# A change to a kernel

A Trainium2 kernel in raw Bass. Each change is traced through the code before it is run; then its result is given, and at the end why.

## The inputs

From the reference program:

~~~python
kernel_name = 'mk_sandwich_d1_jaxref_r4_1a8b54'
~~~

The reference program's inputs, by name, type and shape:

~~~text
L0_attn_x: float32 [16, 1024, 256]
L0_attn_w_in: float32 [256, 1024]
L0_attn_conv_w: float32 [512, 1, 4]
L0_attn_conv_b: float32 [512]
L0_attn_w_xproj: float32 [512, 32]
L0_attn_w_dt: float32 [512, 512]
L0_attn_b_dt: float32 [512]
L0_attn_A_log: float32 [512, 16]
L0_attn_D: float32 [512]
L0_attn_w_out: float32 [512, 256]
L0_attn_ln_g: float32 [256]
L0_attn_ln_b: float32 [256]
L0_ffn_Win: float32 [256, 64]
L0_ffn_bin_: float32 [64]
L0_ffn_W1: float32 [64, 16]
L0_ffn_b1: float32 [64, 16]
L0_ffn_W2: float32 [64, 16]
L0_ffn_b2: float32 [64]
L0_ffn_Wout: float32 [64, 256]
L0_ffn_bout: float32 [256]
~~~

## The kernel

This version passes the check below. Parts that the changes do not touch are left out, as marked.

~~~python
from contextlib import ExitStack
import concourse.bass as bass
from concourse import mybir
F32 = mybir.dt.float32
ALU = mybir.AluOpType
ACT = mybir.ActivationFunctionType
P = 128
B, L, DM = 16, 1024, 256
DI, NS, TAPS = 512, 16, 4
KM, KD = DM // P, DI // P
TT, TC = 256, 512
SUB = TT // P
TILES = B * L // TT
HALF = 8
SLOTS = HALF * KD
M, INNER = 64, 16
HH = INNER // 2
EPS = 1e-5
EXP_CAP = 2.0 ** 60
RING = 8
PAIR = 2
ROWS = 4
DT_AT = (0, 1, 4, 5, 6, 7, 8, 9, 10, 11, 11, 12, 12, 13, 14, 14)
BC_AT = (2, 2, 3, 3)
XH_AT = (15, 15, 16, 16, 18, 19, 20, 21)
CONV_AT = (20, 20, 21, 22, 22, 23, 23, 24, 24, 25, 26, 26, 27, 28, 28, 29)
Z_AT = (25, 27, 29, 30)
PROJ_AT = (15, 16, 17, 17, 18, 18, 19, 19)
LAG_B, LAG_SCAN, LAG_POST, LAG_FFN, LAG_STORE = 1, 3, 5, 6, 7
def at(slots, s):
    return [j for j, slot in enumerate(slots) if slot == s]
def bass_mamba_mlp_sandwich(nc, x, w_in, conv_w, conv_b, w_xproj, w_dt, b_dt, A_log, D, w_out,
                            ln_g, ln_b, Win, bin_, W1, b1, W2, b2, Wout, bout, out):
    with ExitStack() as ctx:
        def sb(name, *shape):
            return ctx.enter_context(nc.sbuf_tensor(name, list(shape), F32))
        def sem(name):
            return ctx.enter_context(nc.semaphore(name))
        b_rows = nc.dram_tensor("b_rows", [TILES, NS, TT], F32).ap()
        gates = nc.dram_tensor("gates", [TILES, P, SUB * DI], F32).ap()
        w_in_sb = sb("w_in_sb", P, KM, 2 * DI)
        w_dt_sb = sb("w_dt_sb", P, KD, DI)
        w_x_sb = sb("w_x_sb", P, KD, 2 * NS)
# ... lines 44 to 51 left out
        d_sb = sb("d_sb", P, KD)
        g_sb = sb("g_sb", P, KM)
        beta_sb = sb("beta_sb", P, KM)
        win_sb = sb("win_sb", P, KM, 2 * M)
        bin_sb = sb("bin_sb", P, 1)
        w1_sb = sb("w1_sb", P, HH)
        b1_sb = sb("b1_sb", P, HH)
        b1f = sb("b1f", P, HH)
        w2_sb = sb("w2_sb", P, HH)
        w2_diag = sb("w2_diag", P, HH, M)
        b2_sb = sb("b2_sb", M, 1)
        wout_sb = sb("wout_sb", M + 1, DM)
# ... lines 64 to 72 left out
        xn = sb("xn", P, SUB, DM)
        xnT = sb("xnT", P, KM, TT)
        xraw = sb("xraw", P, KD, TAPS - 1 + TT)
        tails = sb("tails", P, 5, KD, TAPS - 1)
# ... lines 77 to 100 left out
        x1 = sb("x1", P, 2, SUB, DM)
        x1_stats = sb("x1_stats", P, SUB, 6)
        x1_mv = sb("x1_mv", P, SUB, 2)
        x1_std = sb("x1_std", P, 2, SUB)
        x1n = sb("x1n", P, SUB, DM)
        x1nT = sb("x1nT", P, KM, TT)
        hid = sb("hid", P, 2, TT)
        gT = sb("gT", M + 1, TT)
        f_stats = sb("f_stats", P, SUB, 6)
        f_mv = sb("f_mv", P, SUB, 2)
        f_std = sb("f_std", P, 2, SUB)
        f_shift = sb("f_shift", P, SUB)
        fo = sb("fo", P, SUB, DM)
        x2 = sb("x2", P, SUB, DM)
        def bank(name):
            return ctx.enter_context(nc.psum_tensor(name, [P, 512], F32))
        hT_bank = [bank("hT0"), bank("hT1")]
        lo_bank, hi_bank = bank("lo_bank"), bank("hi_bank")
        mix0, mix1 = bank("mix0"), bank("mix1")
        post_bank, ffn_bank = bank("post_bank"), bank("ffn_bank")
        weights_in = sem("weights_in")
        waits_taken = sem("waits_taken")
# ... lines 123 to 185 left out
        x1_step = sem("x1_step")
        x1_rstd = sem("x1_rstd")
        x1n_ready = sem("x1n_ready")
        x1T_done = sem("x1T_done")
        x1nT_ready = sem("x1nT_ready")
        s_done = sem("s_done")
        hid_ready = sem("hid_ready")
        hid_used = sem("hid_used")
        gT_ready = sem("gT_ready")
        f_done = sem("f_done")
        f_step = sem("f_step")
        f_rstd = sem("f_rstd")
        f_shifted = sem("f_shifted")
        fo_ready = sem("fo_ready")
        x2_ready = sem("x2_ready")
        out_stored = sem("out_stored")
        def wait(eng, s, value):
            if not isinstance(value, int) or value > 0:
                eng.wait_ge(s, value)
        def take_waits(pool):
            pool.sem_inc(waits_taken, 1)
# ... lines 207 to 212 left out
        def over_iterations(eng, body):
            for lo, hi in zip(edges, edges[1:]):
                stages = {
                    "next_x": lo + 1 < TILES,
                    "prep_a": 0 <= lo < TILES,
                    "prep_b": LAG_B <= lo < TILES + LAG_B,
                    "scan": LAG_SCAN <= lo < TILES + LAG_SCAN,
                    "before": LAG_SCAN < lo < TILES + LAG_SCAN,
                    "drain": lo == TILES + LAG_SCAN,
                    "post": LAG_POST <= lo < TILES + LAG_POST,
                    "ffn": LAG_FFN <= lo < TILES + LAG_FFN,
                    "store": LAG_STORE <= lo,
                }
# ... lines 226 to 230 left out
        def adds(s, stages, i, before):
            return (stages["scan"] and (i > 0 or stages["before"])) or (stages["drain"] and i == 0)
# ... lines 233 to 299 left out
        def _(pool):
# ... lines 301 to 314 left out
            def body(it, st):
                tile_x, tile_a, tile_b, half = it + 1, it, it - LAG_B, it - LAG_SCAN
                tile_p, tile_f, tile_o = it - LAG_POST, it - LAG_FFN, it - LAG_STORE
                for s in range(SLOTS):
                    i, d = s // KD, s % KD
                    if st["store"] and s == 3:
                        pool.wait_ge(fo_ready, tile_o + 1)
                        wait(pool, out_stored, 16 * tile_o)
                        take_waits(pool)
                        pool.tensor_tensor(x2[:, :, :], x1[:, tile_o % 2, :, :], fo[:, :, :], ALU.add).then_inc(x2_ready, 1)
                    if st["next_x"] and s == 12:
                        pool.wait_ge(x_step, tile_x + 1)
                        v = x_norm[:, tile_x % 8, 2:6]
# ... lines 328 to 333 left out
                        pool.tensor_copy(xraw[:, :, 0:TAPS - 1], tails[:, tile_a % 4, :, :]).then_inc(head_ready, 1)
                    if st["prep_a"] and s == 27:
                        pool.wait_ge(xraw_ready, 2 * tile_a + 2)
                        pool.wait_ge(head_ready, tile_a + 1)
                        take_waits(pool)
                        pool.tensor_copy(tails[:, tile_a % 4 + 1, :, :], xraw[:, :, TT:TT + TAPS - 1]).then_inc(tail_saved, 1)
                    if st["prep_b"] and s in (18, 23):
                        q = (s == 23)
                        pool.wait_ge(dt_ready, 2 * tile_b + 1 + q)
                        pool.wait_ge(xb_ready, tile_b + 1)
                        if q == 0:
                            if st["scan"]:
                                wait(pool, inp_ready, (tile_b - 2) // 2 * (2 * SLOTS))
                        t0 = (tile_b % 2) * TT
                        take_waits(pool)
                        pool.tensor_tensor(u_sb[:, tile_b // 2 % 2, 2 * q:2 * q + 2, bass.ds(t0, TT)],
                                           dt_sb[:, tile_b // 2 % 2, 2 * q:2 * q + 2, bass.ds(t0, TT)],
                                           xb[:, 2 * q:2 * q + 2, :], ALU.mult).then_inc(u_ready, 1)
                    if st["post"] and s == 10:
                        pool.wait_ge(gate_in, 16 * tile_p + 16)
                        pool.wait_ge(acc_done, ((tile_p // 2) * NS + NS - 1) * 4 + (tile_p % 2) * SUB + SUB)
                        wait(pool, ygT_done, 2 * tile_p)
                        take_waits(pool)
                        pool.tensor_tensor(yg[:, :, :], acc[:, bass.ds((tile_p % 4) * SUB, SUB), :],
                                           gate_r[:, :, :], ALU.mult).then_inc(yg_ready, 1)
                    if st["post"] and s == 26:
                        pool.wait_ge(r_step, 2 * tile_p + 2)
                        pool.tensor_tensor(r_std[:, 1, :], r_std[:, 0, :], minus_half[:, 0:SUB], ALU.pow).then_inc(r_rstd, 1)
                    if st["post"] and s == 28:
                        pool.wait_ge(rn_ready, tile_p + 1)
                        pool.wait_ge(xr_in, 16 * tile_p + 16)
                        wait(pool, x2_ready, tile_p - 1)
                        take_waits(pool)
                        pool.tensor_tensor(x1[:, tile_p % 2, :, :], xr[:, :, :], rn[:, :, :], ALU.add).then_inc(x1_ready, 1)
                    if st["post"] and s == 31:
                        pool.wait_ge(x1_step, tile_p + 1)
                        pool.tensor_tensor(x1_std[:, 1, :], x1_std[:, 0, :], minus_half[:, 0:SUB], ALU.pow).then_inc(x1_rstd, 1)
                    if st["ffn"] and s == 21:
                        pool.wait_ge(f_step, tile_f + 1)
                        pool.tensor_tensor(f_std[:, 1, :], f_std[:, 0, :], minus_half[:, 0:SUB], ALU.pow).then_inc(f_rstd, 1)
                    if st["scan"]:
# ... lines 375 to 387 left out
        def _(act):
# ... lines 389 to 391 left out
            def body(it, st):
                tile_x, tile_a, tile_b, half = it + 1, it, it - LAG_B, it - LAG_SCAN
                tile_p, tile_f, tile_o = it - LAG_POST, it - LAG_FFN, it - LAG_STORE
                for s in range(SLOTS):
                    i, d = s // KD, s % KD
                    if st["scan"]:
# ... lines 398 to 403 left out
                        else:
                            wait(act, state_saved, half * HALF + i + 1 - NS)
                            act.activation(inp[:, pair, 1, 0:1], state[:, chunk % 2, (half * HALF + i) % NS, d:d + 1],
                                           ACT.Copy).then_inc(first_ready, 1)
                        act.activation(decay[:, pair, s % PAIR, 1:], dt_sb[:, chunk % 2, d, :], ACT.Exp,
                                       scale=a_neg[:, (half * HALF + i) % NS, d:d + 1]).then_inc(decay_ready, 1)
                    if st["prep_b"] and s in (14, 19):
                        q = (s == 19)
                        act.wait_ge(dt_mm, 2 * tile_b + 1 + q)
                        wait(act, dt_ready, 2 * tile_b + q)
                        bnk = (lo_bank, hi_bank)[q]
                        for k in range(2):
                            a = act.activation(e_sb[:, k, :], bnk[:, k * TT:(k + 1) * TT], ACT.Exp,
                                               bias=b_dt_sb[:, 2 * q + k:2 * q + k + 1])
                        a.then_inc(e_ready, 1)
                    if st["prep_b"] and s in (16, 21):
                        q = (s == 21)
                        act.wait_ge(e_capped, 2 * tile_b + 1 + q)
                        act.activation(e_sb[:, :, :], e_sb[:, :, :], ACT.Ln, bias=1.0).then_inc(l_ready, 1)
                    if st["prep_b"] and s == 7:
                        act.wait_ge(xb_ready, tile_b + 1)
                        wait(act, xbDT_done, 2 * tile_b)
                        for k in range(KD):
                            a = act.activation(xbD[:, k, :], xb[:, k, :], ACT.Copy, scale=d_sb[:, k:k + 1])
                        a.then_inc(xbD_ready, 1)
                    if st["prep_b"] and s in (13, 15):
                        q = (s == 13)
                        act.wait_ge(xbDT_done, 2 * tile_b + 2 - q)
                        if st["scan"]:
                            wait(act, yg_ready, tile_b - 3)
                        act.activation(acc[:, bass.ds((tile_b % 4) * SUB + q, 1), :].rearrange("p o d -> p (o d)"),
                                       (mix0, mix1)[q][:, :], ACT.Copy).then_inc(acc_init, 1)
                    if st["next_x"] and s == 17:
                        act.wait_ge(x_shifted, tile_x + 1)
                        wait(act, xT_done, tile_x)
                        for q in range(SUB):
                            a = act.activation(xn[:, q, :], xt[:, q, :], ACT.Identity,
                                               scale=x_norm[:, tile_x % 8, 4 + q:5 + q], bias=x_shift[:, q:q + 1])
                        a.then_inc(xn_ready, 1)
                    if st["prep_a"] and s == 12:
                        act.wait_ge(xT_done, tile_a + 1)
                        wait(act, z_done, tile_a)
                        for k in range(KM):
                            a = act.activation(xnT[:, k, :], mix0[:, k * TT:(k + 1) * TT], ACT.Identity,
                                               scale=g_sb[:, k:k + 1], bias=beta_sb[:, k:k + 1])
                        a.then_inc(xnT_ready, 1)
                    if st["prep_a"] and s in (21, 26):
                        q = (s == 26)
                        act.wait_ge(xh_done, 2 * tile_a + 1 + q)
                        wait(act, conv_done, tile_a)
                        wait(act, tail_saved, tile_a)
                        act.activation(xraw[:, 2 * q:2 * q + 2, TAPS - 1:],
                                       (mix1, mix0)[q][:, :].rearrange("p (k t) -> p k t", k=2), ACT.Copy)\
                           .then_inc(xraw_ready, 1)
                    if st["prep_b"] and s == 2:
                        act.preload_act_table_set("silu_and_others")
                        act.wait_ge(conv_done, tile_b + 1)
                        wait(act, u_ready, 2 * tile_b)
                        wait(act, xbD_ready, tile_b)
                        wait(act, dt_mm, 2 * tile_b)
                        for k in range(KD):
# ... lines 465 to 467 left out
                        act.wait_ge(z_done, tile_b + 1)
                        wait(act, gate_stored, 16 * tile_b)
                        for q in range(SUB):
                            a = act.activation(gate_w[:, q, :], (mix1, mix0)[q][:, :], ACT.Silu)
                        a.then_inc(gate_ready, 1)
                        act.preload_act_table_set("natural_log_exp_and_others")
                    if st["ffn"] and s == 2:
                        act.wait_ge(x1T_done, tile_f + 1)
                        act.activation(x1nT[:, :, :], post_bank[:, :].rearrange("p (k t) -> p k t", k=KM),
                                       ACT.Copy).then_inc(x1nT_ready, 1)
                    if st["prep_b"] and s == 8:
                        act.wait_ge(bc_done, tile_b + 1)
                        wait(act, b_stored, 16 * tile_b)
                        wait(act, cT_done, tile_b)
                        act.activation(bc_rows[:, :], mix0[0:2 * NS, 0:TT], ACT.Copy).then_inc(bc_rows_ready, 1)
                    if st["prep_b"] and s == 10:
                        act.wait_ge(cT_done, tile_b + 1)
                        if st["scan"]:
                            wait(act, acc_done, (tile_b - 4) // 2 * (NS * 4))
                        act.activation(c_tok[:, bass.ds((tile_b // 2 % 3) * NS, NS), bass.ds((tile_b % 2) * SUB, SUB)]
                                       .rearrange("p n s -> p s n"),
                                       mix0[:, 0:SUB * 2 * NS].rearrange("p (s n) -> p s n", s=SUB)[:, :, NS:2 * NS],
                                       ACT.Copy).then_inc(c_ready, 1)
                    if st["post"] and s in (16, 18):
                        q = (s == 18)
                        act.wait_ge(ygT_done, 2 * tile_p + 1 + q)
                        wait(act, proj_done, tile_p)
                        act.activation(ygT[:, q, :, :], post_bank[:, :].rearrange("p (k t) -> p k t", k=KD),
                                       ACT.Copy).then_inc(ygT_ready, 1)
                    if st["post"] and s == 23:
                        act.wait_ge(xr_in, 16 * tile_p + 16)
                        wait(act, r_step, 2 * tile_p - 1)
                        for q in range(SUB):
                            a = act.activation(xm[:, q, :], xr[:, q, :], ACT.Identity, bias=x_norm[:, tile_p % 8, q:q + 1])
                        a.then_inc(xm_ready, 1)
                    if st["post"] and s == 28:
                        act.wait_ge(r_shifted, tile_p + 1)
                        wait(act, x1_ready, tile_p)
                        for q in range(SUB):
                            a = act.activation(rn[:, q, :], r_sb[:, q, :], ACT.Identity, scale=r_std[:, 1, q:q + 1],
                                               bias=r_shift[:, q:q + 1])
                        a.then_inc(rn_ready, 1)
                    if st["ffn"] and 6 <= s < 6 + HH:
                        k = s - 6
                        if k == 0:
                            act.wait_ge(s_done, tile_f + 1)
                        wait(act, hid_used, HH * tile_f + max(k - 1, 0))
                        act.activation(hid[:, k % 2, :], post_bank[:, 0:TT], ACT.Relu, scale=w1_sb[:, k:k + 1],
                                       bias=b1f[:, k:k + 1]).then_inc(hid_ready, 1)
                    if st["ffn"] and s == 15:
                        act.wait_ge(hid_used, HH * tile_f + HH)
                        wait(act, f_done, tile_f)
                        act.activation(gT[0:M, :], ffn_bank[0:M, 0:TT], ACT.Identity, bias=b2_sb[:, :]).then_inc(gT_ready, 1)
                    if st["ffn"] and s == 25:
                        act.wait_ge(f_shifted, tile_f + 1)
                        wait(act, x2_ready, tile_f)
                        for q in range(SUB):
                            a = act.activation(fo[:, q, :], ffn_bank[:, q * DM:(q + 1) * DM], ACT.Identity,
                                               scale=f_std[:, 1, q:q + 1], bias=f_shift[:, q:q + 1])
                        a.then_inc(fo_ready, 1)
            over_iterations(act, body)
        @block.tensor
        def _(pe):
# ... lines 531 to 533 left out
            def transpose_to(out_ap, in_ap):
                return pe.transpose(out_ap, in_ap, ident[:, :])
            def body(it, st):
                tile_x, tile_a, tile_b, half = it + 1, it, it - LAG_B, it - LAG_SCAN
                tile_p, tile_f, tile_o = it - LAG_POST, it - LAG_FFN, it - LAG_STORE
                for s in range(SLOTS):
                    i, d = s // KD, s % KD
                    if adds(s, st, i, None):
# ... lines 542 to 550 left out
                        t.then_inc(hT_done, 1)
                    if st["prep_b"]:
                        for j in at(DT_AT, s):
                            k, c = j // KD, j % KD
# ... lines 555 to 558 left out
                            if k % 2 and c == KD - 1:
                                m.then_inc(dt_mm, 1)
                    if st["prep_b"] and s in (8, 10):
                        q = (s == 8)
                        if q:
# ... lines 564 to 579 left out
                    if st["prep_a"]:
                        for j in at(XH_AT, s):
                            k, c = j // KM, j % KM
                            if j == 0:
                                pe.wait_ge(xnT_ready, tile_a + 1)
                            if j % KD == 0:
                                wait(pe, acc_init, 2 * tile_a - 1 + k // 2)
                            m = pe.matmul((mix1, mix0)[k // 2][:, k % 2 * TT:k % 2 * TT + TT],
                                          w_in_sb[:, c, k * P:(k + 1) * P], xnT[:, c, :], start=(c == 0), stop=(c == KM - 1))
                            if k % 2 and c == KM - 1:
                                m.then_inc(xh_done, 1)
                        for j in at(CONV_AT, s):
# ... lines 592 to 601 left out
                        for j in at(Z_AT, s):
                            q, c = j // KM, j % KM
                            if c == 0:
                                pe.wait_ge(xraw_ready, 2 * tile_a + 1 + q)
                            m = pe.matmul((mix1, mix0)[q][:, :], xnT[:, c, q * P:(q + 1) * P], w_in_sb[:, c, DI:2 * DI],
                                          start=(c == 0), stop=(c == KM - 1))
                            if j == len(Z_AT) - 1:
                                m.then_inc(z_done, 1)
                    if st["prep_b"]:
                        for c in at(BC_AT, s):
                            if c == 0:
                                pe.wait_ge(gate_ready, tile_b + 1)
                            m = pe.matmul(mix0[0:2 * NS, 0:TT], w_x_sb[:, c, :], xb[:, c, :], start=(c == 0), stop=(c == KD - 1))
                            if c == KD - 1:
                                m.then_inc(bc_done, 1)
                    if st["prep_b"] and s == 5:
                        pe.wait_ge(bc_rows_ready, tile_b + 1)
                        pe.sem_inc(pe_waits_taken, 1)
                        for q in range(SUB):
                            t = pe.transpose(mix0[:, q * 2 * NS:(q + 1) * 2 * NS], bc_rows[:, q * P:(q + 1) * P],
                                             ident[0:2 * NS, 0:2 * NS])
                        t.then_inc(cT_done, 1)
                    if st["post"] and s in (11, 13):
                        q = (s == 13)
                        if q == 0:
                            pe.wait_ge(yg_ready, tile_p + 1)
                            wait(pe, hid_ready, HH * tile_p)
                        else:
                            pe.wait_ge(ygT_ready, 2 * tile_p + 1)
                        for k in range(KD):
                            t = transpose_to(post_bank[:, k * P:(k + 1) * P], yg[:, q, k * P:(k + 1) * P])
                        t.then_inc(ygT_done, 1)
                    if st["post"]:
                        for j in at(PROJ_AT, s):
                            q, c = j // KD, j % KD
                            if j == 0:
                                pe.wait_ge(ygT_ready, 2 * tile_p + 2)
                            m = pe.matmul(post_bank[:, q * DM:(q + 1) * DM], ygT[:, q, c, :], w_out_sb[:, c, :],
                                          start=(c == 0), stop=(c == KD - 1))
                            if j == len(PROJ_AT) - 1:
                                m.then_inc(proj_done, 1)
                    if st["post"] and s == 30:
                        pe.wait_ge(x1n_ready, tile_p + 1)
                        pe.wait_ge(r_step, 2 * tile_p + 1)
                        for k in range(KM):
                            for q in range(SUB):
                                t = transpose_to(post_bank[:, k * TT + q * P:k * TT + (q + 1) * P], x1n[:, q, k * P:(k + 1) * P])
                        t.then_inc(x1T_done, 1)
                    if st["ffn"] and s in (1, 2):
                        c = s - 1
                        if c == 0:
                            pe.wait_ge(x1nT_ready, tile_f + 1)
                        m = pe.matmul(post_bank[:, 0:TT], win_sb[:, c, :], x1nT[:, c, :], start=(c == 0), stop=(c == KM - 1))
                        if c == KM - 1:
                            m.then_inc(s_done, 1)
                    if st["ffn"] and 3 <= s < 3 + HH:
                        k = s - 3
                        pe.wait_ge(hid_ready, HH * tile_f + k + 1)
                        if k == 0:
                            wait(pe, fo_ready, tile_f)
                        pe.matmul(ffn_bank[0:M, 0:TT], w2_diag[:, k, :], hid[:, k % 2, :], start=(k == 0),
                                  stop=(k == HH - 1)).then_inc(hid_used, 1)
                    if st["ffn"] and s in (13, 14):
                        q = s - 13
                        if q == 0:
                            pe.wait_ge(gT_ready, tile_f + 1)
                        m = pe.matmul(ffn_bank[:, q * DM:(q + 1) * DM], gT[:, q * P:(q + 1) * P], wout_sb[:, :],
                                      start=True, stop=True)
                        if q:
                            m.then_inc(f_done, 1)
            over_iterations(pe, body)
        @block.vector
        def _(dve):
# ... lines 675 to 678 left out
            for k in range(KD):
                for c in range(TAPS):
                    dve.tensor_scalar(conv_diag[:, k, c, :], ident[:, :], conv_w_sb[:, k, c:c + 1], None, ALU.mult)
            for k in range(HH):
                dve.tensor_scalar(w2_diag[:, k, :], ident2[:, :], w2_sb[:, k:k + 1], None, ALU.mult)
            dve.memset(gT[M:M + 1, :], 1.0)
            dve.scalar_tensor_tensor(b1f[:, :], w1_sb[:, :], bin_sb[:, 0:1], b1_sb[:, :], ALU.mult, ALU.add)\
               .then_inc(const_dve, 1)
            def body(it, st):
                tile_x, tile_a, tile_b, half = it + 1, it, it - LAG_B, it - LAG_SCAN
                tile_p, tile_f, tile_o = it - LAG_POST, it - LAG_FFN, it - LAG_STORE
                for s in range(SLOTS):
                    i, d = s // KD, s % KD
                    if st["next_x"] and s == 5:
                        dve.wait_ge(x_in, 16 * tile_x + 16)
                        for q in range(SUB):
                            o = dve.bn_stats(x_stats[:, q, :], xt[:, q, :])
                        o.then_inc(x_stats_done, 1)
                    if st["ffn"] and s == 16:
                        dve.wait_ge(f_done, tile_f + 1)
                        for q in range(SUB):
                            o = dve.bn_stats(f_stats[:, q, :], ffn_bank[:, q * DM:(q + 1) * DM])
                        o.then_inc(f_stats_done, 1)
                    if st["post"] and s == 21:
                        dve.wait_ge(r_step, 2 * tile_p + 1)
                        for q in range(SUB):
                            o = dve.bn_stats(r_stats[:, q, :], r_sb[:, q, :])
                        o.then_inc(r_stats_done, 1)
                    if st["post"] and s == 26:
                        dve.wait_ge(x1_ready, tile_p + 1)
                        for q in range(SUB):
# ... lines 710 to 723 left out
                            pair = s // PAIR % (RING // PAIR)
                            dve.tensor_tensor_scan(h[:, hb, d:d + PAIR, :].rearrange("p k t -> p (k t)")[:, 1:],
                                                   decay[:, pair, :, :].rearrange("p k t -> p (k t)")[:, 1:],
                                                   inp[:, pair, :, :].rearrange("p k t -> p (k t)")[:, 1:],
                                                   state[:, chunk % 2, (half * HALF + i) % NS, d:d + 1],
                                                   ALU.mult, ALU.add).then_inc(scan_done, PAIR)
                    if st["next_x"] and s == 5:
                        dve.wait_ge(x_stats_done, tile_x + 1)
                        dve.sem_inc(dve_waits_taken, 1)
                        for q in range(SUB):
                            o = dve.bn_aggr(x_mv[:, q, :], x_stats[:, q, :])
                        o.then_inc(x_mv_done, 1)
                    if st["ffn"] and s == 16:
                        dve.wait_ge(f_stats_done, tile_f + 1)
                        dve.sem_inc(dve_waits_taken, 1)
                        for q in range(SUB):
                            o = dve.bn_aggr(f_mv[:, q, :], f_stats[:, q, :])
                        o.then_inc(f_mv_done, 1)
                    if st["post"] and s == 21:
                        dve.wait_ge(r_stats_done, tile_p + 1)
                        dve.sem_inc(dve_waits_taken, 1)
                        for q in range(SUB):
                            o = dve.bn_aggr(r_mv[:, q, :], r_stats[:, q, :])
                        o.then_inc(r_mv_done, 1)
                    if st["post"] and s == 26:
                        dve.wait_ge(x1_stats_done, tile_p + 1)
                        dve.sem_inc(dve_waits_taken, 1)
# ... lines 751 to 761 left out
                        y = acc[:, bass.ds((step // NS % 2) * 4 + da, 1), :].rearrange("p o d -> p (o d)")
                        dve.scalar_tensor_tensor(y, hT_bank[da % 2][:, :], c_tok[:, step % (3 * NS), da:da + 1], y,
                                                 ALU.mult, ALU.add).then_inc(acc_done, 1)
                    if st["scan"] and d == KD - 1:
                        dve.wait_ge(scan_done, half * SLOTS + s + 1)
                        dve.tensor_scalar(state[:, 1, (half * HALF + i) % NS, :], h[:, hb, :, TC], 1.0, None, ALU.mult).then_inc(state_saved, 1)
                    if st["next_x"] and s == 5:
                        dve.wait_ge(x_mv_done, tile_x + 1)
                        slot8 = tile_x % 8
                        dve.tensor_scalar(x_norm[:, slot8, 0:2], x_mv[:, :, 0], -1.0, None, ALU.mult)
                        dve.tensor_scalar(x_norm[:, slot8, 2:4], x_mv[:, :, 1], EPS, None, ALU.add)
                        dve.tensor_scalar(x_norm[:, slot8, 4:6], x_mv[:, :, 1], 1.0 + EPS, EPS * EPS, ALU.mult, ALU.add)\
                           .then_inc(x_step, 1)
                    if st["next_x"] and s == 9:
                        dve.wait_ge(x_rstd, tile_x + 1)
                        wait(dve, xn_ready, tile_x)
                        dve.tensor_tensor(x_shift[:, :], x_norm[:, tile_x % 8, 0:2], x_norm[:, tile_x % 8, 4:6], ALU.mult)\
                           .then_inc(x_shifted, 1)
                    if st["prep_b"] and s in (11, 16):
                        q = (s == 16)
                        dve.wait_ge(e_ready, 2 * tile_b + 1 + q)
                        dve.tensor_scalar(e_sb[:, :, :], e_sb[:, :, :], EXP_CAP, None, ALU.min).then_inc(e_capped, 1)
                    if st["prep_b"] and s in (13, 18):
                        q = (s == 18)
                        dve.wait_ge(l_ready, 2 * tile_b + 1 + q)
# ... lines 787 to 790 left out
                        for k in range(2):
                            o = dve.scalar_tensor_tensor(
                                dt_sb[:, tile_b // 2 % 2, 2 * q + k, bass.ds((tile_b % 2) * TT, TT)],
                                bnk[:, k * TT:(k + 1) * TT], b_dt_sb[:, 2 * q + k:2 * q + k + 1], e_sb[:, k, :],
                                ALU.add, ALU.max)
                        o.then_inc(dt_ready, 1)
                    if st["post"] and s == 20:
                        dve.wait_ge(xm_ready, tile_p + 1)
                        dve.wait_ge(proj_done, tile_p + 1)
                        wait(dve, rn_ready, tile_p)
                        for q in range(SUB):
                            o = dve.scalar_tensor_tensor(r_sb[:, q, :], xm[:, q, :], x_norm[:, tile_p % 8, 2 + q:3 + q],
                                                         post_bank[:, q * DM:(q + 1) * DM], ALU.mult, ALU.add)
                        o.then_inc(r_step, 1)
                    if st["post"] and s == 21:
                        dve.wait_ge(r_mv_done, tile_p + 1)
                        dve.tensor_scalar(r_std[:, 0, :], r_mv[:, :, 1], EPS, None, ALU.add).then_inc(r_step, 1)
                    if st["post"] and s == 23:
                        dve.wait_ge(r_rstd, tile_p + 1)
                        wait(dve, rn_ready, tile_p)
                        dve.scalar_tensor_tensor(r_shift[:, :], r_mv[:, :, 0], -1.0, r_std[:, 1, :], ALU.mult, ALU.mult)\
                           .then_inc(r_shifted, 1)
                    if st["post"] and s == 26:
                        dve.wait_ge(x1_mv_done, tile_p + 1)
                        dve.tensor_scalar(x1_std[:, 0, :], x1_mv[:, :, 1], EPS, None, ALU.add).then_inc(x1_step, 1)
                    if st["post"] and s == 28:
                        dve.wait_ge(x1_rstd, tile_p + 1)
                        wait(dve, x1T_done, tile_p)
# ... lines 819 to 821 left out
                        o.then_inc(x1n_ready, 1)
                    if st["ffn"] and s == 16:
                        dve.wait_ge(f_mv_done, tile_f + 1)
                        dve.tensor_scalar(f_std[:, 0, :], f_mv[:, :, 1], EPS, None, ALU.add).then_inc(f_step, 1)
                    if st["ffn"] and s == 19:
                        dve.wait_ge(f_rstd, tile_f + 1)
                        wait(dve, fo_ready, tile_f)
                        dve.scalar_tensor_tensor(f_shift[:, :], f_mv[:, :, 0], -1.0, f_std[:, 1, :], ALU.mult, ALU.mult)\
                           .then_inc(f_shifted, 1)
            over_iterations(dve, body)
N_WEIGHTS = 24
_INS = ["x", "w_in", "conv_w", "conv_b", "w_xproj", "w_dt", "b_dt", "A_log", "D", "w_out", "ln_g", "ln_b"]
_FFN = ["Win", "bin_", "W1", "b1", "W2", "b2", "Wout", "bout"]
def kernel(**inputs):
# ... lines 836 to 841 left out
    for name in ["L0_attn_" + n for n in _INS] + ["L0_ffn_" + n for n in _FFN]:
        a = _np.ascontiguousarray(inputs[name])
        arrays[f"in_{name}_dram"] = a
        args.append(nc.dram_tensor(f"in_{name}_dram", a.shape, _mybir.dt.from_np(a.dtype), kind="ExternalInput").ap())
    shape = inputs["L0_attn_x"].shape
    args.append(nc.dram_tensor("out_0_dram", shape, _mybir.dt.float32, kind="ExternalOutput").ap())
# ... lines 848 to 851 left out
~~~

## The check

Each version is built for the chip and then run in the instruction-level simulator with its race detector on. The run must end, and the outputs must be finite and agree with the reference within bounds. A version can fail by a data race, a semaphore race, a deadlock, NaN or inf, wrong values, a read of memory that it has not written, or a refusal by the build. The simulator fills memory that was never written with NaN and refuses most reads of bytes that still belong to an earlier tile.

## Change 1, to the kernel above

~~~diff
--- before.py
+++ after.py
@@ -22,10 +22,10 @@
 ROWS = 4
 DT_AT = (0, 1, 4, 5, 6, 7, 8, 9, 10, 11, 11, 12, 12, 13, 14, 14)
 BC_AT = (2, 2, 3, 3)
-XH_AT = (15, 15, 16, 16, 18, 19, 20, 21)
+XH_AT = (15, 16, 16, 17, 18, 19, 20, 21)
 CONV_AT = (20, 20, 21, 22, 22, 23, 23, 24, 24, 25, 26, 26, 27, 28, 28, 29)
 Z_AT = (25, 27, 29, 30)
-PROJ_AT = (15, 16, 17, 17, 18, 18, 19, 19)
+PROJ_AT = (13, 14, 15, 15, 16, 17, 17, 18)
 LAG_B, LAG_SCAN, LAG_POST, LAG_FFN, LAG_STORE = 1, 3, 5, 6, 7
 def at(slots, s):
     return [j for j, slot in enumerate(slots) if slot == s]
@@ -337,8 +337,8 @@
                         pool.wait_ge(head_ready, tile_a + 1)
                         take_waits(pool)
                         pool.tensor_copy(tails[:, tile_a % 4 + 1, :, :], xraw[:, :, TT:TT + TAPS - 1]).then_inc(tail_saved, 1)
-                    if st["prep_b"] and s in (18, 23):
-                        q = (s == 23)
+                    if st["prep_b"] and s in (20, 25):
+                        q = (s == 25)
                         pool.wait_ge(dt_ready, 2 * tile_b + 1 + q)
                         pool.wait_ge(xb_ready, tile_b + 1)
                         if q == 0:
@@ -416,8 +416,8 @@
                             a = act.activation(e_sb[:, k, :], bnk[:, k * TT:(k + 1) * TT], ACT.Exp,
                                                bias=b_dt_sb[:, 2 * q + k:2 * q + k + 1])
                         a.then_inc(e_ready, 1)
-                    if st["prep_b"] and s in (16, 21):
-                        q = (s == 21)
+                    if st["prep_b"] and s in (17, 22):
+                        q = (s == 22)
                         act.wait_ge(e_capped, 2 * tile_b + 1 + q)
                         act.activation(e_sb[:, :, :], e_sb[:, :, :], ACT.Ln, bias=1.0).then_inc(l_ready, 1)
                     if st["prep_b"] and s == 7:
@@ -455,7 +455,7 @@
                         act.activation(xraw[:, 2 * q:2 * q + 2, TAPS - 1:],
                                        (mix1, mix0)[q][:, :].rearrange("p (k t) -> p k t", k=2), ACT.Copy)\
                            .then_inc(xraw_ready, 1)
-                    if st["prep_b"] and s == 2:
+                    if st["prep_b"] and s == 5:
                         act.preload_act_table_set("silu_and_others")
                         act.wait_ge(conv_done, tile_b + 1)
                         wait(act, u_ready, 2 * tile_b)
@@ -471,7 +471,7 @@
                             a = act.activation(gate_w[:, q, :], (mix1, mix0)[q][:, :], ACT.Silu)
                         a.then_inc(gate_ready, 1)
                         act.preload_act_table_set("natural_log_exp_and_others")
-                    if st["ffn"] and s == 2:
+                    if st["ffn"] and s == 5:
                         act.wait_ge(x1T_done, tile_f + 1)
                         act.activation(x1nT[:, :, :], post_bank[:, :].rearrange("p (k t) -> p k t", k=KM),
                                        ACT.Copy).then_inc(x1nT_ready, 1)
@@ -488,13 +488,13 @@
                                        .rearrange("p n s -> p s n"),
                                        mix0[:, 0:SUB * 2 * NS].rearrange("p (s n) -> p s n", s=SUB)[:, :, NS:2 * NS],
                                        ACT.Copy).then_inc(c_ready, 1)
-                    if st["post"] and s in (16, 18):
-                        q = (s == 18)
+                    if st["post"] and s in (14, 16):
+                        q = (s == 16)
                         act.wait_ge(ygT_done, 2 * tile_p + 1 + q)
                         wait(act, proj_done, tile_p)
                         act.activation(ygT[:, q, :, :], post_bank[:, :].rearrange("p (k t) -> p k t", k=KD),
                                        ACT.Copy).then_inc(ygT_ready, 1)
-                    if st["post"] and s == 23:
+                    if st["post"] and s == 22:
                         act.wait_ge(xr_in, 16 * tile_p + 16)
                         wait(act, r_step, 2 * tile_p - 1)
                         for q in range(SUB):
@@ -512,7 +512,7 @@
                         if k == 0:
                             act.wait_ge(s_done, tile_f + 1)
                         wait(act, hid_used, HH * tile_f + max(k - 1, 0))
-                        act.activation(hid[:, k % 2, :], post_bank[:, 0:TT], ACT.Relu, scale=w1_sb[:, k:k + 1],
+                        act.activation(hid[:, k % 2, :], ffn_bank[:, TT:], ACT.Relu, scale=w1_sb[:, k:k + 1],
                                        bias=b1f[:, k:k + 1]).then_inc(hid_ready, 1)
                     if st["ffn"] and s == 15:
                         act.wait_ge(hid_used, HH * tile_f + HH)
@@ -621,11 +621,11 @@
                             t = pe.transpose(mix0[:, q * 2 * NS:(q + 1) * 2 * NS], bc_rows[:, q * P:(q + 1) * P],
                                              ident[0:2 * NS, 0:2 * NS])
                         t.then_inc(cT_done, 1)
-                    if st["post"] and s in (11, 13):
-                        q = (s == 13)
+                    if st["post"] and s in (9, 11):
+                        q = (s == 11)
                         if q == 0:
                             pe.wait_ge(yg_ready, tile_p + 1)
-                            wait(pe, hid_ready, HH * tile_p)
+                            wait(pe, x1nT_ready, tile_p)
                         else:
                             pe.wait_ge(ygT_ready, 2 * tile_p + 1)
                         for k in range(KD):
@@ -651,18 +651,17 @@
                         c = s - 1
                         if c == 0:
                             pe.wait_ge(x1nT_ready, tile_f + 1)
-                        m = pe.matmul(post_bank[:, 0:TT], win_sb[:, c, :], x1nT[:, c, :], start=(c == 0), stop=(c == KM - 1))
+                            wait(pe, fo_ready, tile_f)
+                        m = pe.matmul(ffn_bank[:, TT:], win_sb[:, c, :], x1nT[:, c, :], start=(c == 0), stop=(c == KM - 1))
                         if c == KM - 1:
                             m.then_inc(s_done, 1)
                     if st["ffn"] and 3 <= s < 3 + HH:
                         k = s - 3
                         pe.wait_ge(hid_ready, HH * tile_f + k + 1)
-                        if k == 0:
-                            wait(pe, fo_ready, tile_f)
                         pe.matmul(ffn_bank[0:M, 0:TT], w2_diag[:, k, :], hid[:, k % 2, :], start=(k == 0),
                                   stop=(k == HH - 1)).then_inc(hid_used, 1)
-                    if st["ffn"] and s in (13, 14):
-                        q = s - 13
+                    if st["ffn"] and s in (12, 13):
+                        q = s - 12
                         if q == 0:
                             pe.wait_ge(gT_ready, tile_f + 1)
                         m = pe.matmul(ffn_bank[:, q * DM:(q + 1) * DM], gT[:, q * P:(q + 1) * P], wout_sb[:, :],
@@ -689,7 +688,7 @@
                 tile_p, tile_f, tile_o = it - LAG_POST, it - LAG_FFN, it - LAG_STORE
                 for s in range(SLOTS):
                     i, d = s // KD, s % KD
-                    if st["next_x"] and s == 5:
+                    if st["next_x"] and s == 6:
                         dve.wait_ge(x_in, 16 * tile_x + 16)
                         for q in range(SUB):
                             o = dve.bn_stats(x_stats[:, q, :], xt[:, q, :])
@@ -699,7 +698,7 @@
                         for q in range(SUB):
                             o = dve.bn_stats(f_stats[:, q, :], ffn_bank[:, q * DM:(q + 1) * DM])
                         o.then_inc(f_stats_done, 1)
-                    if st["post"] and s == 21:
+                    if st["post"] and s == 20:
                         dve.wait_ge(r_step, 2 * tile_p + 1)
                         for q in range(SUB):
                             o = dve.bn_stats(r_stats[:, q, :], r_sb[:, q, :])
@@ -727,7 +726,7 @@
                                                    inp[:, pair, :, :].rearrange("p k t -> p (k t)")[:, 1:],
                                                    state[:, chunk % 2, (half * HALF + i) % NS, d:d + 1],
                                                    ALU.mult, ALU.add).then_inc(scan_done, PAIR)
-                    if st["next_x"] and s == 5:
+                    if st["next_x"] and s == 6:
                         dve.wait_ge(x_stats_done, tile_x + 1)
                         dve.sem_inc(dve_waits_taken, 1)
                         for q in range(SUB):
@@ -739,7 +738,7 @@
                         for q in range(SUB):
                             o = dve.bn_aggr(f_mv[:, q, :], f_stats[:, q, :])
                         o.then_inc(f_mv_done, 1)
-                    if st["post"] and s == 21:
+                    if st["post"] and s == 20:
                         dve.wait_ge(r_stats_done, tile_p + 1)
                         dve.sem_inc(dve_waits_taken, 1)
                         for q in range(SUB):
@@ -765,7 +764,7 @@
                     if st["scan"] and d == KD - 1:
                         dve.wait_ge(scan_done, half * SLOTS + s + 1)
                         dve.tensor_scalar(state[:, 1, (half * HALF + i) % NS, :], h[:, hb, :, TC], 1.0, None, ALU.mult).then_inc(state_saved, 1)
-                    if st["next_x"] and s == 5:
+                    if st["next_x"] and s == 6:
                         dve.wait_ge(x_mv_done, tile_x + 1)
                         slot8 = tile_x % 8
                         dve.tensor_scalar(x_norm[:, slot8, 0:2], x_mv[:, :, 0], -1.0, None, ALU.mult)
@@ -794,7 +793,7 @@
                                 bnk[:, k * TT:(k + 1) * TT], b_dt_sb[:, 2 * q + k:2 * q + k + 1], e_sb[:, k, :],
                                 ALU.add, ALU.max)
                         o.then_inc(dt_ready, 1)
-                    if st["post"] and s == 20:
+                    if st["post"] and s == 19:
                         dve.wait_ge(xm_ready, tile_p + 1)
                         dve.wait_ge(proj_done, tile_p + 1)
                         wait(dve, rn_ready, tile_p)
@@ -802,10 +801,10 @@
                             o = dve.scalar_tensor_tensor(r_sb[:, q, :], xm[:, q, :], x_norm[:, tile_p % 8, 2 + q:3 + q],
                                                          post_bank[:, q * DM:(q + 1) * DM], ALU.mult, ALU.add)
                         o.then_inc(r_step, 1)
-                    if st["post"] and s == 21:
+                    if st["post"] and s == 20:
                         dve.wait_ge(r_mv_done, tile_p + 1)
                         dve.tensor_scalar(r_std[:, 0, :], r_mv[:, :, 1], EPS, None, ALU.add).then_inc(r_step, 1)
-                    if st["post"] and s == 23:
+                    if st["post"] and s == 22:
                         dve.wait_ge(r_rstd, tile_p + 1)
                         wait(dve, rn_ready, tile_p)
                         dve.scalar_tensor_tensor(r_shift[:, :], r_mv[:, :, 0], -1.0, r_std[:, 1, :], ALU.mult, ALU.mult)\
~~~

### Trace

1. The diff, hunk by hunk.
 - `XH_AT`: slots of the x-half matmuls (mix1, mix0; `xh_done`). `PROJ_AT`: projection starts at 13, ends at 18 (`post_bank`, `proj_done`).
 - Pool: `u_sb` product from 18/23 to 20/25 (`u_ready`).
 - ACT: Ln from 16/21 to 17/22 (`l_ready`); Silu block from 2 to 5; `x1nT` copy from 2 to 5; `ygT` copies from 16/18 to 14/16; `xm` from 23 to 22.
 - ACT: `hid` source from `post_bank[:, 0:TT]` to `ffn_bank[:, TT:]`.
 - PE: `yg` transposes from 11/13 to 9/11, with `hid_ready` replaced by `wait(pe, x1nT_ready, tile_p)`.
 - PE: the `s` matmul now writes `ffn_bank[:, TT:]`; the `fo_ready` wait moves to it from the w2 matmul; the output matmuls move from 13/14 to 12/13.
 - DVE: x statistics from 5 to 6; `r_sb` from 20 to 19; r statistics from 21 to 20; `r_shift` from 23 to 22.

2. `XH_AT`. With KM = 2, j = 0..7 gives k = j // 2 at slots 15,16 / 16,17 / 18,19 / 20,21. The k = 1 end is at 17 and the k = 3 end at 21. ACT reads at 21 and 26 behind `xh_done` 2·tile_a+1 and +2. The two groups in one bank run one after the other, so this closes.

3. `PROJ_AT` and the `ygT` copies. For tile_p = 0, PE transposes at 9 after `yg_ready` 1 (Pool, slot 10). ACT copies at 14 after `ygT_done` 1; PE at 11 waits `ygT_ready` 1; ACT at 16 waits `ygT_done` 2; PE projects from 13 after `ygT_ready` 2. Could PE, blocked at 11 until ACT reaches 14, hold ACT up? ACT at 13 needs `xbDT_done` 2·tile_b+1, issued at PE slot 8. ACT at 14 needs `dt_mm` 2·tile_b+1, which `DT_AT` entry 7 gives at slot 9. The hid activations up to slot 13 need PE's w2 matmuls, of which the last is at slot 10. These lie before PE slot 11. The issue slot of `xT_done` is in lines 564-579, left out; no printed line makes a cycle.

4. Later Ln and `u`. DVE at 13 waits `l_ready` +1 (ACT 17), which needs `e_capped` from DVE 11. ACT at 19 waits `dt_ready` 2·tile_b+1 from DVE 13, and `dt_mm` +2 from PE slot 14, which follows `ygT_ready` 2 at ACT 16. DVE at 18 waits ACT 22, which needs DVE 16. Pool at 20 and 25 follow DVE 13 and 18. No cycle in these. The Silu of the following tile waits `u_ready` 2·tile_b, so `xb` is not overwritten early.

5. Silu and `x1nT` at 5. PE blocks at slots 0 and 1 for `xb` and `x1nT`, both produced at ACT slot 5. ACT waits there on `conv_done` and `x1T_done`, which come from PE's preceding iteration, slots up to 30. ACT has decays for slots 0 to 4 before that, and a ring of 8 refers them to scans of the previous iteration. The ring waits themselves are in left-out lines, so this rests on the ring length and is not proven.

6. `r` chain. ACT 22 writes `xm` behind `xr_in` and `r_step` 2·tile_p-1, the previous tile's first step, so the old `xm` has been read. DVE 19 waits `xm_ready` and `proj_done` (PE 18). Statistics at 20 give `r_step` 2·tile_p+2, Pool at 26 raises `r_rstd`, DVE 22 consumes it. Pool slots up to 25 need ring entries up to 17, scanned by DVE before 22. The x statistics at 6 still precede DVE's `x_rstd` wait at 9. Closed on the printed waits.

7. Replaced wait on `post_bank`. With tile_f = tile_p - 1, `x1nT_ready` ≥ tile_p means the copy of tile_f has finished. The `s` product no longer lives in `post_bank`, so that copy is the last reader before the transposes. For tile_p = 1 the value is 1, raised for tile_f = 0. Removing `hid_ready` is sound for this bank.

8. `ffn_bank` across tiles. `wait(pe, fo_ready, tile_f)` now precedes the `s` matmul, so the previous tile's `fo` has been read before columns 256..511 are overwritten; the w2 matmuls follow on PE in order. The output matmuls wait `gT_ready`, and ACT writes `gT` after all hid reads, so `s` is dead when q = 1 overwrites it. Could `start=(k == 0)` of w2 damage `s`? The flag clears has-written bits, not data, and the `s` sum is complete, so values survive.

9. `ffn_bank` within a tile. Is a hid read ordered with the w2 matmuls? One bank is 512 fp32 per partition; `[P, 512]` fills it, and `TT:` is columns 256..511 of the same bank as `ffn_bank[0:M, 0:TT]`.
 - ACT: `wait(act, hid_used, HH * tile_f + max(k - 1, 0))`, read of `ffn_bank[:, TT:]`, partitions 0..127, then `hid_ready`.
 - PE: `pe.wait_ge(hid_ready, HH * tile_f + k + 1)`, write of `ffn_bank[0:M, 0:TT]`, partitions 0..63, then `hid_used`.

10. First trip, tile_f = 0. ACT k = 0 reads and raises `hid_ready` to 1. PE matmul 0 may start. ACT k = 1 waits `hid_used` ≥ 0, which the helper drops altogether. So ACT read 1 and PE write 0 have no edge between them.
 Next, ACT k = 2 waits `hid_used` 1, so matmul 0 is done; matmul 1 waits `hid_ready` 2. Read 2 and write 1 are then both free. At k = 7 ACT waits 6, so matmul 5 is done and matmul 6 is still loose. Every tile repeats the pattern with 8·tile_f added.

11. Do disjoint columns save it? The Trainium skill's PSUM page says that a TensorE write and a ScalarE read in one bank and 32-partition quadrant collide even at disjoint columns, with no arbitration by hardware, and tells the author to guard by bank × quadrant. Here quadrants 0 and 1 are common to both. The double-buffered `hid[:, k % 2, :]` deliberately lets the two engines overlap. Before the change the read was in `post_bank` and the write in `ffn_bank`, different banks, so this overlap was harmless; the change removes that separation without adding a wait.

12. Other candidates: operands stay legal, `ffn_bank[:, TT:]` is [128, 256] and matches `hid[:, k % 2, :]`, no shape or space grows, and data flow is right in value. The printed waits show no cycle. The fault met first is the unordered PE write and ACT read of `ffn_bank`, present from the first feed-forward tile on; the read of `hid` k = 1 against matmul k = 0 is the earliest pair. The forecast is a race on the PSUM bank.

Verdict before the run: it fails with a data race (chance of passing: 6 in 100).

### Result

The version failed with a data race.

~~~text
PsumBankConflict: PSUM bank conflict (core 0): PE WRITE(ffn_bank) and the earlier Activation READ(ffn_bank) both use PSUM bank 7, partitions 0-31, and nothing orders them: the earlier instruction is Activation instruction #314 and engine PE is only synchronized with Activation instructions through #307.
Prior Instruction I-2391 : ACT Activation out=[dt.float32@hid_set+256:[[512, 128], [1, 256]]] in=[dt.float32@ffn_bank_set+256:[[512, 128], [1, 256]], dt.float32@b1f_set+1:[[8, 128], [1, 1]], dt.float32@w1_sb_set+1:[[8, 128], [1, 1]], 0] func=ActivationFunctionType.Relu  update:S[hid_ready]++1
Current Instruction I-5422 :  PE Matmult wait:S[hid_ready]>=1 out=[dt.float32@ffn_bank_set:[[512, 64], [1, 256]]] in=[dt.float32@hid_set:[[512, 128], [1, 256]], dt.float32@w2_diag_set:[[512, 128], [1, 64]]] start_tensor_calc=True stop_tensor_calc=False tile_size=(128, 64) tile_position=(0, 0)  update:S[hid_used]++1
~~~

## Trying a fix

Step 10 found this: ACT's read into `hid_set+256` is k = 1, and PE's matmul waits only `hid_ready` 1. The message's bank 7, partitions 0-31, is `ffn_bank`. Making ACT wait for matmul k - 1 supplies the edge; all eight banks are taken.

~~~diff
--- before.py
+++ after.py
@@ -512,5 +512,5 @@
                         if k == 0:
                             act.wait_ge(s_done, tile_f + 1)
-                        wait(act, hid_used, HH * tile_f + max(k - 1, 0))
+                        wait(act, hid_used, HH * tile_f + k)
                         act.activation(hid[:, k % 2, :], ffn_bank[:, TT:], ACT.Relu, scale=w1_sb[:, k:k + 1],
                                        bias=b1f[:, k:k + 1]).then_inc(hid_ready, 1)
~~~

Read k now follows matmul k - 1, and matmul k follows read k through `hid_ready`, so the bank accesses alternate in every tile. The new risk is a cycle: ACT slot 6 + k needs PE slot 2 + k. For k = 7 that is PE slot 9, behind Pool slot 10 but before PE's block at slot 11. For k = 3, PE slot 5 needs only ACT slot 8. Left-out waits and a hidden second fault remain possible, but a pass is likely. Chance of passing: 85 in 100.

The patched version passed the check.

The run confirms that the added order satisfies the check; the patched version was not run on a chip. The patch cures the fault and gives up the overlap of hid read k with w2 matmul k - 1, so two `hid` slots are no longer needed. Returning the product to `post_bank` would keep that overlap but undo part of the change. By the `hid_used` wait, "ACT slot 6 + k needs PE slot 2 + k" holds from k = 1; at k = 0 that wait needs the previous tile's last matmul, and `s_done` gives PE slot 2.

## Why change 1 failed

The deciding rule, guard PSUM by bank and 32-partition quadrant, is in the message and in the Trainium skill's PSUM page.

A chip would be harmed where the two accesses overlap in time (not run): that page reports `PSUM_COLLISION`, status 1004, and wrong read data even at disjoint columns.

The trace in hindsight. The forecast was right. Steps 9 to 11 decided it, and step 10 named the very pair in the message.

Steps 3 and 5 rested partly on left-out lines: the issue of `xT_done` and the ring waits. Step 6 leaned on the ring as well. Step 5 also counts one decay too few: the scan block stands first in ACT's slot, so the decay of slot 5 precedes the Silu block too. With a ring of 8 it still refers to the previous iteration, so the step's conclusion is unchanged.

The patched version keeps the slot moves and passes, which settles those doubts in the simulator only. The trace named no second fault, and the run of the patched version showed none.

To carry over. When an operand moves into a PSUM bank that another engine also reads or writes, recheck every semaphore pair between the two engines, double-buffered ones above all: disjoint columns of one bank and quadrant still need an order, and a lag of one that was safe across two banks is then a conflict.
